# A change to a kernel

A Trainium2 kernel in raw Bass. Each change is traced through the code before it is run; then its result is given, and at the end why.

## The kernel

This version passes the check below. Parts that the changes do not touch are left out, as marked.

~~~python
from contextlib import ExitStack
import numpy as np
import concourse.bass as bass
from concourse import mybir
F32 = mybir.dt.float32
F32R = mybir.dt.float32r
F16 = mybir.dt.float16
BF16 = mybir.dt.bfloat16
U8 = mybir.dt.uint8
I32 = mybir.dt.int32
ALU = mybir.AluOpType
ACT = mybir.ActivationFunctionType
AX_X = mybir.AxisListType.X
P = 128
D = 512
KC = D // P
BATCH, SEQ = 16, 64
TOKENS = BATCH * SEQ
TILES = TOKENS // P
CTX = 512
MC = CTX // P
LN_EPS = 1e-5
SIGN_SHIFTS = (2.0 ** -4, 2.0 ** -5)
class Core:
    def __init__(self, nc):
        self.nc = nc
        self.sems = []
    def sbuf(self, stack, name, shape, dtype=F32):
        return stack.enter_context(self.nc.sbuf_tensor(name, shape, dtype))
    def psum(self, stack, name, shape, dtype=F32):
        return stack.enter_context(self.nc.psum_tensor(name, shape, dtype))
    def sem(self, stack, name):
        s = self.nc.alloc_semaphore(name)
        self.sems.append(s)
        return s
# ... lines 36 to 38 left out
        self.sems = []
class Front:
    def __init__(self, core, stack, tag):
        sb = lambda n, s, d=F32: core.sbuf(stack, f"{tag}_{n}", s, d)
# ... lines 43 to 45 left out
        self.xT_hi = sb("xT_hi", [P, KC, 2 * P], F32R)
        self.xT_lo = sb("xT_lo", [P, KC, 2 * P], F32R)
        self.stats_ok, self.var_ok, self.rstd_ok, self.xn_ok, self.xT_done, self.xhi_ok, self.xlo_ok = (
            core.sem(stack, f"{tag}_{n}") for n in ("stats_ok", "var_ok", "rstd_ok", "xn_ok", "xT_done", "xhi_ok", "xlo_ok"))
class HeadWeights:
    def __init__(self, core, stack, tag, m_hi, m_lo, wqT, wk_raw, wv_raw, wk_hi, wq_hi, wk_lo, wv_lo, io, scale):
        sb = lambda n, s, d=F32: core.sbuf(stack, f"{tag}_{n}", s, d)
        sem = lambda n: core.sem(stack, f"{tag}_{n}")
        self.core, self.io, self.scale = core, io, scale
        self.wk_raw, self.wv_raw, self.wqT = wk_raw, wv_raw, wqT
        self.wk_hi, self.wq_hi, self.wv_hi = wk_hi[:, :, :], wq_hi[:, :, :], m_hi[:, :, :]
        self.wk_lo, self.wq_lo, self.wv_lo = wk_lo[:, :, :], m_lo[:, :, :], wv_lo[:, :, :]
# ... lines 58 to 73 left out
    def load(self, sp):
        io, rows = self.io, lambda w: w.rearrange("(c p) n -> p c n", p=P)
# ... lines 76 to 103 left out
    def copy_queries(self, act, cs):
        for c in cs:
            act.wait_ge(self.prep_pe, 3 + c)
            act.copy(self.wq_hi[:, c, :], self.core.bank[self.G_BANK[c]][:, :]).then_inc(self.hi_ok, 1)
    def copy_raw(self, act, hi, raw):
        act.wait_ge(self.raw_in, 48)
        act.copy(hi, raw[:, :, :]).then_inc(self.hi_ok, 1)
# ... lines 111 to 120 left out
    def split_queries(self, dve, cs, made):
        for n, c in enumerate(cs):
            dve.wait_ge(self.hi_ok, made + n + 1)
            dve.tensor_tensor(self.wq_lo[:, c, :], self.core.bank[self.G_BANK[c]][:, :], self.wq_hi[:, c, :].bitcast(F32),
                              ALU.subtract).then_inc(self.lo_ok, 1)
    def split_raw(self, dve, lo, raw, hi, made):
# ... lines 127 to 133 stand in the diff
    PT = 2 * P
    with ExitStack() as st:
        sb = lambda n, s, d=F32: core.sbuf(st, f"{tag}_{n}", s, d)
        sem = lambda n: core.sem(st, f"{tag}_{n}")
        far = lambda n, s, d=F32, stack=st: stack.enter_context(nc.sbuf_tensor(f"{tag}_{n}", s, d, side="right"))
        if proj is None:
            with ExitStack() as early:
                vw_sb = far("vw", [P, KC, D], stack=early)
# ... lines 142 to 151 stand in the diff
            bq_sb = far("bq", [P, KC])
            bk_sb = far("bk", [P, KC])
# ... lines 154 to 163 left out
            clipped = [sb(f"clipped{s}", [P, CTX]) for s in range(2)]
            rowc = [sb(f"rowc{s}", [P, 2]) for s in range(2)]
        slot = lambda n, shape, d=F32: [sb(f"{n}{s}", shape, d) for s in range(2)]
        stats, mv, xn, xT_hi, xT_lo = front.stats, front.mv, front.xn, front.xT_hi, front.xT_lo
        qT = sb("qT", [P, KC, PT])
        e_sb = slot("e", [P, CTX])
# ... lines 170 to 177 stand in the diff
        cT, cN = context if context is not None else (slot("cT", [P, 2, KC, CTX]), slot("cN", [P, 2, MC, D]))
        bank = core.bank
        S_BANK = ET_BANK = AT_BANK = [0, 1]
        X_BANK = O_BANK = [2, 3]
        Q_BANK = [4, 5]
        AV_BANK = Y_BANK = [6, 7]
        M_BANK = [4, 5, 6, 7] if biases is None else [0, 1, 4, 5]
# ... lines 185 to 191 left out
        v_in = sem("value_weights_in")
# ... lines 193 to 201 left out
        vsplit = sem("vsplit")
# ... lines 203 to 216 left out
        aT_done = sem("aT_done")
        aT_ok = sem("aT_ok")
# ... lines 219 to 224 stand in the diff
        rows_v = ctx_rows.rearrange("(t b) (c p) d -> t p b c d", b=2, p=P)
        cols_v = ctx_cols.rearrange("(t b) (c p) m -> t p b c m", b=2, p=P)
        n_small = 2 if proj is not None else 3
        n_v = 2 if proj is not None else 1
        @block.sync
        def _(sp):
            if freed is not None:
                sp.wait_ge(*freed["weights"])
            for k in range(KC):
                for dst, src in ((qw_sb, qw), (kw_sb, kw)):
                    sp.dma_start(dst[:, k, :], src[k * P:(k + 1) * P, :]).then_inc(qk_in[k], 16)
                if k == 0 and x is not None:
                    tiles = x.rearrange("(t p) d -> p t d", p=P)
                    sp.dma_start(xres[:, 0:2, :], tiles[:, 0:2, :]).then_inc(first_x_in, 16)
                    sp.dma_start(ident[:, :], identity).then_inc(ident_in, 16)
            sp.dma_start(bias_sb[:, :], out_bias.partition_broadcast(P)).then_inc(small_in, 16)
            if context is not None:
                sp.dma_start(vw_sb[:, :, :], vw.rearrange("(c p) n -> p c n", p=P)).then_inc(v_in, 16)
            if proj is not None:
                sp.dma_start(mask_i[:, :], mask).then_inc(small_in, 16)
            else:
                sp.dma_start(bq_sb[:, :], biases[0]).then_inc(small_in, 16)
                sp.dma_start(bk_sb[:, :], biases[1]).then_inc(small_in, 16)
            if freed is not None:
                sp.wait_ge(*freed["context"])
# ... lines 250 to 254 left out
            if freed is not None:
                sp.wait_ge(*freed["rest"])
# ... lines 257 to 259 left out
            if context is None:
                sp.dma_start(vw_sb[:, :, :], vw.rearrange("(c p) n -> p c n", p=P)).then_inc(v_in, 16)
# ... lines 262 to 279 left out
        def _(pe):
# ... lines 281 to 321 left out
            def turn(i, last):
# ... lines 323 to 365 left out
                if proj is None:
                    for s in range(2):
                        pe.wait_ge(aT_ok, 2 * i + s + 1)
                        pe.wait_ge(vsplit, 2)
                        for n, (l, r) in enumerate(((aT_hi[s], v_hi), (aT_hi[s], v_lo), (aT_lo[s], v_hi))):
                            if n == 2:
                                pe.wait_ge(alo_ok, 2 * i + s + 1)
                            for k in range(KC):
                                mm = pe.matmul(bank[Y_BANK[s]][:, :], l[:, k, :], r[:, k, :],
                                               start=(n == 0 and k == 0), stop=(n == 2 and k == KC - 1))
                        mm.then_inc(y_done, 1)
                else:
                    if last and following is not None:
# ... lines 379 to 398 stand in the diff
            turn(TILES // 2 - 1, True)
        @block.scalar
        def _(act):
            act.preload_act_table(ACT.Exp)
            as_chunks = lambda ps: ps.rearrange("p (k n) -> p k n", k=KC)
            def copy_x(n, s):
                act.wait_ge(xT_done, 2 * n + s + 1)
                act.copy(xT_hi[:, :, s * P:(s + 1) * P], as_chunks(bank[X_BANK[s]][:, :])).then_inc(xhi_ok, 1)
            def copy_queries(n, half):
                act.wait_ge(q_done, 2 * n + half + 1)
                if proj is not None:
                    act.mul(qT[:, 2 * half:2 * half + 2, :], bank[Q_BANK[half]][:, :].rearrange("p (a n) -> p a n", a=2), scale).then_inc(qT_ok, 1)
                else:
                    for a in range(2):
                        c = 2 * half + a
                        ins = act.activation(qT[:, c, :], bank[Q_BANK[half]][:, a * PT:(a + 1) * PT], ACT.Identity,
                                             bias=u_col[:, c:c + 1], scale=scale)
                    ins.then_inc(qT_ok, 1)
            for c in range(KC):
                act.wait_ge(m_done, c + 1)
                act.copy(m_hi[:, c, :], bank[M_BANK[c]][:, :]).then_inc(m_hi_ok, 1)
            for s in range(2):
                copy_x(0, s)
            if proj is None:
                act.wait_ge(dve_prep, 1)
            for half in range(2):
                copy_queries(0, half)
# ... lines 426 to 432 stand in the diff
                    act.activation(e_sb[s][:, :], scores[:, :], ACT.Exp, bias=small[s][:, 0:1],
                                   accum_out=small[s][:, 1:2]).then_inc(e_ok, 1)
                    if s == 0 and (not last or following is not None):
                        for n in range(2):
                            copy_x(i + 1, n)
                    if proj is None:
                        act.wait_ge(eT_done, 2 * i + s + 1)
# ... lines 440 to 446 stand in the diff
                    act.wait_ge(av_done, 2 * i + s + 1)
                    act.wait_ge(rinv_ok, 2 * i + s + 1)
                    act.activation(a_sb[s][:, :], bank[AV_BANK[s]][:, :], ACT.Copy, scale=small[s][:, 2:3]).then_inc(a_ok, 1)
                    if s == 0 and last and following is not None:
# ... lines 451 to 469 stand in the diff
            def layernorm(first, n):
                for s in range(2):
                    dve.bn_stats(stats[:, s, :], xres[:, first + s, :]).then_inc(stats_ok, 1)
                dve.wait_ge(stats_ok, 2 * n + 2)
                dve.memset(core.spare[:, 0:1], 0.0)
                for s in range(2):
                    dve.bn_aggr(mv[:, s, 0:2], stats[:, s, :]).then_inc(var_ok, 1)
                dve.wait_ge(rstd_ok, 2 * n + 2)
                for s in range(2):
                    dve.tensor_scalar(xn[s][:, :], xres[:, first + s, :], mv[:, s, 0:1], mv[:, s, 3:4],
                                      ALU.subtract, ALU.mult).then_inc(xn_ok, 1)
            def split_x(n):
                for s in range(2):
                    dve.wait_ge(xhi_ok, 2 * n + s + 1)
                    at = slice(s * P, (s + 1) * P)
                    dve.tensor_tensor(xT_lo[:, :, at], as_chunks(bank[X_BANK[s]][:, :]), xT_hi[:, :, at].bitcast(F32),
                                      ALU.subtract).then_inc(xlo_ok, 1)
# ... lines 487 to 509 left out
            for c in range(KC):
                dve.wait_ge(m_hi_ok, c + 1)
                dve.tensor_tensor(m_lo[:, c, :], bank[M_BANK[c]][:, :], m_hi[:, c, :].bitcast(F32), ALU.subtract).then_inc(m_lo_ok, 1)
            split_x(0)
            if proj is None:
                dve.wait_ge(rows_done, 1)
                dve.tensor_scalar(w_row[:, :], bank[6][:, :], scale, None, ALU.mult)
                dve.tensor_scalar(u_col[:, :], bank[7][:, 0:KC], scale, None, ALU.mult)
                dve.tensor_scalar(row0[:, :], bank[7][:, KC:KC + 1], scale, None, ALU.mult).then_inc(dve_prep, 1)
                dve.wait_ge(dve_prep, 1)
# ... lines 520 to 530 stand in the diff
                        dve.tensor_scalar(clipped[s][:, :], bank[S_BANK[s]][:, :], rowc[s][:, 1:2], -clip,
                                          ALU.add, ALU.max).then_inc(clip_ok, 1)
                        dve.wait_ge(clip_ok, 4 * i + 2 * s + 1)
                        dve.tensor_scalar(clipped[s][:, :], clipped[s][:, :], clip, None, ALU.min).then_inc(clip_ok, 1)
# ... lines 535 to 539 left out
                    if s == 0 and (not last or following is not None):
                        split_x(i + 1)
                    if s == 0 and last and following is not None:
                        following.scale_square(dve)
                if first and proj is None:
                    dve.wait_ge(vsplit, 1)
                    dve.tensor_tensor(v_lo[:, :, :], vw_sb[:, :, :], v_hi[:, :, :].bitcast(F32), ALU.subtract).then_inc(vsplit, 1)
                for s in range(2):
                    dve.wait_ge(e_ok, 2 * i + s + 1)
                    dve.reciprocal(small[s][:, 2:3], small[s][:, 1:2]).then_inc(rinv_ok, 1)
                    if proj is not None:
                        dve.wait_ge(eT_done, 2 * i + s + 1)
# ... lines 552 to 578 stand in the diff
            def rstd(n):
                pool.wait_ge(var_ok, 2 * n + 2)
                pool.tensor_tensor(mv[:, :, 2], mv[:, :, 1], core.eps[:, 0:1].to_broadcast([P, 2]), ALU.add).then_inc(rstd_ok, 1)
                pool.wait_ge(rstd_ok, 2 * n + 1)
                pool.tensor_tensor(mv[:, :, 3], mv[:, :, 2], core.minus_half[:, 0:1].to_broadcast([P, 2]), ALU.pow).then_inc(rstd_ok, 1)
            if biases is not None:
                pool.wait_ge(small_in, 16 * n_small)
                pool.memset(ones[:, :], 1.0).then_inc(prep, 1)
                for n, (mix, weights, by) in enumerate(((q_mix, qw_sb, bk_sb), (k_mix, kw_sb, bq_sb))):
                    for k in range(KC):
# ... lines 589 to 592 left out
                        pool.tensor_scalar(part[:, :], weights[:, k, :], by[:, k:k + 1], None, ALU.mult).then_inc(mix_ok, 1)
# ... lines 594 to 602 left out
            if x is not None:
                pool.memset(core.minus_half[:, :], -0.5).then_inc(const_ok, 1)
                pool.memset(core.eps[:, :], LN_EPS).then_inc(const_ok, 1)
# ... lines 606 to 620 stand in the diff
    xres, ident = core.xres, core.ident
    HD = D // heads
    PT = 2 * P
# ... lines 624 to 626 left out
    with ExitStack() as st:
        sb = lambda n, s, d=F32: core.sbuf(st, f"{tag}_{n}", s, d)
        sem = lambda n: core.sem(st, f"{tag}_{n}")
        bq_col, bk_col, bk_spread, out_bias, spread = weights.bq_col, weights.bk_col, weights.bk_spread, weights.out_bias, weights.spread
        wk_hi, wq_hi, wv_hi = weights.wk_hi, weights.wq_hi, weights.wv_hi
        wk_lo, wq_lo, wv_lo = weights.wk_lo, weights.wq_lo, weights.wv_lo
        stats, mv, xn, xT_hi, xT_lo = front.stats, front.mv, front.xn, front.xT_hi, front.xT_lo
# ... lines 634 to 645 left out
        scales_in, sgn, out_scale = sign_scales
        s_abs = sb("s_abs", [P, 4])
        bank = core.bank
        K_BANK = [4, 5]
        Q_BANK = [0, 1]
        S_BANK = [[0, 1], [2, 3]]
        F_BANK = [4, 5]
        V_BANK = [6, 7]
# ... lines 654 to 688 left out
        as_chunks = lambda ps: ps.rearrange("p (k n) -> p k n", k=KC)
# ... lines 690 to 696 left out
        def _(pe):
# ... lines 698 to 749 left out
            def turn(i, first, last):
                if first:
                    pe.wait_ge(weights.lo_ok, 2 + KC)
                pe.wait_ge(xhi_ok, 2 * (FIRST + i) + 2)
                pe.wait_ge(xlo_ok, 2 * (FIRST + i) + 2)
                project_transposed(K_BANK, wk_hi, wk_lo, k_done)
                project_transposed(Q_BANK, wq_hi, wq_lo, q_done)
                pe.wait_ge(k0_ok, i + 1)
                pe.wait_ge(q_read, 2 * i + 1)
                scores(0, 0)
                pe.wait_ge(k1_ok, i + 1)
                pe.wait_ge(q_read, 2 * i + 2)
                scores(0, 1)
                if not first:
                    transpose_signs(i - 1)
                if not first:
                    pe.wait_ge(att_ok, 2 * i)
                project_values(0)
                scores(1, 0)
                scores(1, 1)
                project_values(1)
                if not last:
                    pe.wait_ge(e_ok, 4 * i + 2)
                    transpose_x(i + 1)
                if not first:
                    pe.wait_ge(flo_ok, 2 * i)
                transpose_weights(i, 0, 0)
                transpose_weights(i, 0, 1)
                transpose_weights(i, 1, 0)
                attend(i, 0)
                transpose_weights(i, 1, 1)
                attend(i, 1)
# ... lines 782 to 801 left out
            def turn(i, first, last):
                act.wait_ge(k_done, 2 * i + 1)
                for c in range(2):
                    for j in range(4):
                        ins = act.activation(k_diag[:, c, :, j, :],
                                             bank[K_BANK[0]][:, c * PT:(c + 1) * PT].rearrange("p (t n) -> p t n", n=SEQ),
                                             ACT.Identity, bias=bk_spread[:, c, j:j + 1], scale=spread[:, j:j + 1])
                ins.then_inc(k0_ok, 1)
                for g in range(2):
                    act.wait_ge(q_done, 2 * i + g + 1)
                    for a in range(2):
                        c = 2 * g + a
                        ins = act.activation(qT[:, c, :], bank[Q_BANK[g]][:, a * PT:(a + 1) * PT], ACT.Identity,
                                             bias=bq_col[:, c:c + 1])
                    ins.then_inc(q_read, 1)
                exponentials(i, 0, 0)
                exponentials(i, 0, 1)
                if not first:
                    for s in range(2):
                        act.wait_ge(fT_done, 2 * i + s - 1)
                        act.copy(fT_hi[:, :, bass.ts(2 * i + s - 2, P)], as_chunks(bank[F_BANK[s]][:, :])).then_inc(fhi_ok, 1)
                act.wait_ge(v_done, 2 * i + 1)
                if first:
                    act.wait_ge(set_ok, 1)
                for b in range(2):
                    for a in range(2):
                        v_pairs = bank[V_BANK[0]][SEQ * b:SEQ * (b + 1), :].rearrange("p (m a e) -> p m a e", a=2, e=HD)
                        ins = act.copy(v_diag[0][SEQ * a:SEQ * (a + 1), b, :, a, :], v_pairs[:, :, a, :])
                ins.then_inc(v0_ok, 1)
                exponentials(i, 1, 0)
                if not last:
                    copy_x(i + 1)
                exponentials(i, 1, 1)
# ... lines 835 to 953 left out
            def rstd(n):
                pool.wait_ge(var_ok, 2 * (FIRST + n) + 2)
                pool.tensor_tensor(mv[:, :, 2], mv[:, :, 1], core.eps[:, 0:1].to_broadcast([P, 2]), ALU.add).then_inc(rstd_ok, 1)
                pool.wait_ge(rstd_ok, 2 * (FIRST + n) + 1)
                pool.tensor_tensor(mv[:, :, 3], mv[:, :, 2], core.minus_half[:, 0:1].to_broadcast([P, 2]), ALU.pow).then_inc(rstd_ok, 1)
# ... lines 959 to 972 left out
            def turn(i, first, last, again=True):
                if not first:
                    normalise_signs(i - 1, again)
                for s in range(2):
                    pool.wait_ge(xn_ok, 2 * (FIRST + i) + s + 1)
                    pool.tensor_tensor(xres[:, 2 * i + s, :], xres[:, 2 * i + s, :], out_bias[:, :], ALU.add).then_inc(xb_ok, 1)
                if not last:
                    rstd(i + 1)
# ... lines 981 to 985 left out
def rotary_attention(core, tag, heads, wq, wk, wv, bq, bk, bv, scale, mask, rope, wo, bo, ahead):
# ... lines 987 to 989 left out
    F = heads * HD
    NB = F // D
    FC = F // P
    GROUPS = 4
    AB = FC // GROUPS
    PT = 2 * P
    PAIRS = heads // 2
    HB = D // HD
    TURNS = TILES // 2
    with ExitStack() as st:
        sb = lambda n, s, d=F32: core.sbuf(st, f"{tag}_{n}", s, d)
        sem = lambda n: core.sem(st, f"{tag}_{n}")
# ... lines 1002 to 1009 left out
        wq_lo, wk_lo, wv_lo = (w_lo[n] for n in "qkv")
        wo_lo = sb("wo_lo", [P, FC, D], F32R)
        aT_hi = sb("aT_hi", [P, FC, P], F32R)
        aT_lo = sb("aT_lo", [P, FC, P], F32R)
        wq_hi, wk_hi, wv_hi = (sb(f"w{n}_hi", [P, KC, F], F32R) for n in "qkv")
# ... lines 1015 to 1021 left out
        xT_hi = sb("xT_hi", [P, KC, PT], F32R)
        xT_lo = sb("xT_lo", [P, KC, PT], F32R)
# ... lines 1024 to 1038 left out
        bank = core.bank
        S_BANK = [[0, 1], [2, 3]]
        PROJ_BANK = [4, 5, 0, 1]
        PT_BANK = [4, 5]
        V_BANK = [[6, 7], [0, 1]]
        AV_BANK = [6, 7]
        AT_BANK = [[0, 1], [4, 5]]
# ... lines 1046 to 1077 left out
        aT_ok = sem("aT_ok")
        alo_ok = sem("alo_ok")
# ... lines 1080 to 1083 left out
        block = st.enter_context(nc.Block())
# ... lines 1085 to 1098 left out
        as_chunks = lambda ps: ps.rearrange("p (k n) -> p k n", k=4)
# ... lines 1100 to 1224 left out
        def _(act):
# ... lines 1226 to 1239 left out
            def turn(i, first):
                for m, (done, read, col, by) in enumerate(((k_done, k_read, bk_col, 1.0), (q_done, q_read, bq_col, scale))):
                    for g in range(GROUPS):
                        act.wait_ge(done, GROUPS * i + g + 1)
                        if 4 * m + g > 0:
                            act.wait_ge(prod_ok, 8 * i + 4 * m + g)
                        for a in range(2):
                            c = g + GROUPS * a
                            ins = act.activation(pair[:, a, :], bank[PROJ_BANK[g]][:, a * PT:(a + 1) * PT], ACT.Identity,
                                                 bias=col[:, c:c + 1], scale=by)
                        ins.then_inc(read, 1)
                        if first and g % 2 == 1:
                            split_piece((2 + m) * NB + g // 2)
                def copy_weights(s):
                    for n in range(2):
                        act.wait_ge(pT_done, 4 * i + 2 * s + n + 1)
                        act.copy(pT[n][:, :, :], as_chunks(bank[PT_BANK[n]][:, :])).then_inc(pT_ok, 1)
                def copy_outputs(s):
                    act.wait_ge(aT_done, 2 * i + s + 1)
                    for n in range(NB):
                        act.copy(aT_hi[:, 4 * n:4 * n + 4, :], as_chunks(bank[AT_BANK[s][n]][:, :])).then_inc(aT_ok, 1)
                for s in range(2):
                    for n in range(2):
                        act.wait_ge(max_ok, 4 * i + 2 * s + n + 1)
                        for j in range(8):
                            h = 8 * n + j
                            ins = act.activation(e_sb[n][:, j * SEQ:(j + 1) * SEQ], bank[S_BANK[s][n]][:, j * SEQ:(j + 1) * SEQ], ACT.Exp,
                                                 bias=nmax[s][:, h:h + 1], accum_out=total[s][:, h:h + 1])
                        ins.then_inc(e_ok, 1)
                    copy_weights(s)
                copy_x(i + 1)
                copy_outputs(0)
                copy_outputs(1)
# ... lines 1273 to 1276 left out
        def _(dve):
            def layernorm(first, n):
                for s in range(2):
                    dve.bn_stats(stats[:, s, :], xres[:, first + s, :]).then_inc(stats_ok, 1)
                dve.wait_ge(stats_ok, 2 * n + 2)
                dve.memset(core.spare[:, 0:1], 0.0)
                for s in range(2):
                    dve.bn_aggr(mv[:, s, 0:2], stats[:, s, :]).then_inc(var_ok, 1)
                dve.wait_ge(rstd_ok, 2 * n + 2)
                for s in range(2):
                    dve.tensor_scalar(xn[s][:, :], xres[:, first + s, :], mv[:, s, 0:1], mv[:, s, 3:4],
                                      ALU.subtract, ALU.mult).then_inc(xn_ok, 1)
# ... lines 1289 to 1308 left out
            def copy_values(i, s, banks=range(NB)):
                for n in banks:
                    dve.wait_ge(v_done, NB * (2 * i + s) + n + 1)
                    for b in range(2):
                        for a in range(2):
                            half = slice(SEQ * b, SEQ * (b + 1))
                            pairs = lambda ap: ap.rearrange("p (m a e) -> p m a e", a=2, e=HD)[:, :, a, :]
                            dst = v_diag[SEQ * a:SEQ * (a + 1), b, n * HB // 2:(n + 1) * HB // 2, a, :]
                            ins = dve.tensor_tensor(dst, pairs(bank[V_BANK[s][n]][half, :]), pairs(bv_row[half, n * D:(n + 1) * D]), ALU.add)
# ... lines 1318 to 1333 left out
            def split_outputs(i, s):
                for n in range(NB):
                    dve.wait_ge(aT_ok, NB * (2 * i + s) + n + 1)
                    ins = dve.tensor_tensor(aT_lo[:, 4 * n:4 * n + 4, :], as_chunks(bank[AT_BANK[s][n]][:, :]),
# ... lines 1338 to 1343 left out
            def turn(i, first):
# ... lines 1345 to 1347 left out
                def spread_keys(s, g):
                    if 4 * s + g >= 2:
                        dve.wait_ge(s_done, 8 * i + 4 * s + g - 1)
                    for a in range(AB):
                        ins = dve.tensor_tensor(
# ... lines 1353 to 1356 left out
                for n in range(2 * GROUPS):
# ... lines 1358 to 1365 left out
                    for t in range(2):
                        ins = dve.tensor_tensor(flat(prods[t]), flat(pair[:, :, :]), table(t), ALU.mult)
# ... lines 1368 to 1402 left out
        def _(pool):
            def rstd(n):
                pool.wait_ge(var_ok, 2 * n + 2)
                pool.tensor_tensor(mv[:, :, 2], mv[:, :, 1], core.eps[:, 0:1].to_broadcast([P, 2]), ALU.add).then_inc(rstd_ok, 1)
                pool.wait_ge(rstd_ok, 2 * n + 1)
                pool.tensor_tensor(mv[:, :, 3], mv[:, :, 2], core.minus_half[:, 0:1].to_broadcast([P, 2]), ALU.pow).then_inc(rstd_ok, 1)
            rstd(0)
            pool.memset(v_diag[:, :, :, :, :], 0.0).then_inc(set_ok, 1)
            pool.wait_ge(small_in, 16 * n_small)
            with pool.Fori(0, TURNS) as i:
# ... lines 1413 to 1415 left out
                for n in range(2 * GROUPS):
                    dst = (kT if n < GROUPS else qT)[:, n % GROUPS, :, :]
                    pool.wait_ge(prod_ok, 8 * i + n + 1)
# ... lines 1419 to 1425 stand in the diff
    HC = H // P
    HALVES = 2
    HT = TOKENS // HALVES
    RAW = KC
    with ExitStack() as st:
        sb = lambda n, s, d=F32: core.sbuf(st, f"{tag}_{n}", s, d)
        sem = lambda n: core.sem(st, f"{tag}_{n}")
        w1_sb = sb("w1", [P, HC, HC, P], BF16)
        w2_sb = sb("w2", [P, HC, D], BF16)
        raw = [bits[:, n, :] for n in range(RAW)]
        a_hi = sb("a_hi", [P, HC, HT], F16)
        a_lo = sb("a_lo", [P, HC, HT], F16)
        with ExitStack() as early:
# ... lines 1439 to 1444 left out
        rstd = sb("rstd", [P, 2])
# ... lines 1446 to 1533 left out
        def _(dve):
# ... lines 1535 to 1540 left out
            def split_last():
                for s in range(2):
                    dve.wait_ge(xhi_ok, s + 1)
                    at = slice((TILES - 2 + s) * P, (TILES - 1 + s) * P)
                    dve.tensor_tensor(xT_lo[:, :, at], x_bank[s][:, :].rearrange("p (k n) -> p k n", k=KC), xT_hi[:, :, at],
                                      ALU.subtract).then_inc(xlo_ok, 1)
            for half in range(HALVES):
                for layer in range(2):
# ... lines 1549 to 1552 left out
                    with dve.Fori(0, HC // 2) as i:
                        for s in range(2):
# ... lines 1555 to 1557 left out
                            dve.tensor_tensor(lo[:, 2 * i + s, :], act32[s][:, :], hi[:, 2 * i + s, :], ALU.subtract).then_inc(hlo_ok, 1)
# ... lines 1559 to 1565 left out
        def _(pool):
# ... lines 1567 to 1572 left out
            pool.tensor_tensor(rstd[:, :], var[:, :], core.minus_half[:, 0:1].to_broadcast([P, 2]), ALU.pow).then_inc(rstd_ok, 1)
            for f in range(HC):
                if f < 4:
                    pool.wait_ge(h_done, 4 * f + 3)
                else:
                    pool.wait_ge(h_done, HC + f - 3)
                pool.wait_ge(raw_in[f % RAW], 16 * (f // RAW + 1))
                pool.tensor_scalar(w1_sb[:, f, :, :], raw[f % RAW].rearrange("p (k f) -> p k f", k=HC), 2.0, -1.0,
                                   ALU.mult, ALU.add).then_inc(w1_ok, 1)
            for n in range(W2_RAW):
                pool.wait_ge(raw_in[n], 16 * (HC // RAW + 1))
# ... lines 1584 to 1589 stand in the diff
    xres, ident = core.xres, core.ident
    I = w_gate.shape[0]
# ... lines 1592 to 1597 left out
    with ExitStack() as st:
        sb = lambda n, s, d=F32: core.sbuf(st, f"{tag}_{n}", s, d)
        sem = lambda n: core.sem(st, f"{tag}_{n}")
        with ExitStack() as early:
            xn = core.sbuf(early, f"{tag}_xn", [P, TILES, D])
# ... lines 1603 to 1619 left out
        rstd = sb("rstd", [P, TILES])
# ... lines 1621 to 1674 left out
        block = st.enter_context(nc.Block())
# ... lines 1676 to 1796 left out
        def _(dve):
# ... lines 1798 to 1887 left out
            for t in range(TILES):
                at = slice(t * P, (t + 1) * P)
                dve.wait_ge(hr_a, t + 1)
                dve.tensor_scalar(inner_q[:, :, at], inner[:, :, at], ROUND - QMAX - 1.0, ROUND, ALU.max, ALU.subtract).then_inc(hr_b, 1)
# ... lines 1892 to 1898 left out
        def _(pool):
            pool.wait_ge(var_ok, TILES + 1)
            pool.tensor_tensor(rstd[:, :], var[:, :], expo[:, :], ALU.pow).then_inc(rstd_ok, 1)
# ... lines 1902 to 1911 left out
def program(nc, io):
    with ExitStack() as stack:
        core = Core(nc)
        core.xres = core.sbuf(stack, "xres", [P, TILES, D])
        core.ident = core.sbuf(stack, "ident", [P, P])
        core.minus_half = core.sbuf(stack, "minus_half", [P, 1])
        core.eps = core.sbuf(stack, "eps", [P, 1])
        core.stats = core.sbuf(stack, "stats", [P, TILES, 6])
        core.spare = core.sbuf(stack, "spare", [P, 8])
        core.bank = [core.psum(stack, f"bank{n}", [P, D]) for n in range(8)]
        core.identity_b = io["identity_b"]
        core.spread = io["spread"]
        rows = lambda w: w.rearrange("(c p) n -> p c n", p=P)
        sign_stack = ExitStack()
        phases = ExitStack()
        with ExitStack() as queries_weights:
# ... lines 1928 to 1942 stand in the diff
            sign_inputs = tuple(sign_stack.enter_context(nc.sbuf_tensor(f"f0_{n}", [P, KC, TOKENS], F16, side="right"))
                                for n in ("xT_hi", "xT_lo"))
            sgn, out_scale, scales_in = (sign_stack.enter_context(nc.sbuf_tensor(f"f0_{n}", [P, width], F32, side="right"))
                                         for n, width in (("sgn", 2), ("out_scale", 1), ("scales_in", 3)))
# ... lines 1947 to 1953 stand in the diff
        with ExitStack() as st:
            left = lambda n, s, d=F32: core.sbuf(st, f"x1_{n}", s, d)
            context = [[left(f"{n}{s}", [P, 2, KC, CTX]) for s in range(2)] for n in ("cT", "cN")]
            right = lambda stack, n, s, d=F32: stack.enter_context(nc.sbuf_tensor(f"x1_{n}", s, d, side="right"))
            with ExitStack() as early:
                qw, kw = (right(early, n, [P, KC, D]) for n in ("qw", "kw"))
            outputs = [[right(st, f"{n}{s}", [P, KC, P], F32R) for s in range(2)] for n in ("aT_hi", "aT_lo")]
# ... lines 1961 to 1963 left out
            cross_attention(core, block, "x1", front, qw, kw, m_hi, m_lo, io["ctx_rows"], io["ctx_cols"], io["x1_qw"], io["x1_kw"],
                            io["x1_vw"], io["x1_vb"], float(1.0 / np.sqrt(D).astype(np.float32)), biases=(io["x1_qb"], io["x1_kb"]),
                            clip=100.0, ahead=[(rows(io[f"s1_w{n}"]), on_chip[n][:, :, :]) for n in "kq"], context=context, outputs=outputs, freed=freed)
# ... lines 1967 to 1972 left out
def layout(inp):
# ... lines 1974 to 1983 left out
    io = {
# ... lines 1985 to 2021 left out
OUT = "out_0_dram"
def kernel(**inputs):
# ... lines 2024 to 2027 left out
    io = {n: nc.dram_tensor(f"in_{n}_dram", a.shape, mybir.dt.from_np(a.dtype), kind="ExternalInput").ap() for n, a in arrays.items()}
    io["out"] = nc.dram_tensor(OUT, (TOKENS, D), F32, kind="ExternalOutput").ap()
# ... lines 2030 to 2032 left out
~~~

## The check

Each version is built for the chip and then run in the instruction-level simulator with its race detector on. The run must end, and the outputs must be finite and agree with the reference within bounds. A version can fail by a data race, a semaphore race, a deadlock, NaN or inf, wrong values, a read of memory that it has not written, or a refusal by the build. The simulator fills memory that was never written with NaN and refuses most reads of bytes that still belong to an earlier tile.

## Change 1, to the kernel above

~~~diff
--- before.py
+++ after.py
@@ -127,7 +127,7 @@
         dve.wait_ge(self.hi_ok, made)
         dve.tensor_tensor(lo, raw[:, :, :], hi.bitcast(F32), ALU.subtract).then_inc(self.lo_ok, 1)
 def cross_attention(core, block, tag, front, qw_sb, kw_sb, m_hi, m_lo, ctx_rows, ctx_cols, qw, kw, vw, out_bias, scale, mask=None, proj=None,
-                    biases=None, clip=None, ahead=(), x=None, identity=None, following=None, context=None, outputs=None, freed=None):
+                    biases=None, clip=None, ahead=(), x=None, identity=None, following=None, spare_weights=None, context=None, outputs=None, freed=None):
     nc = core.nc
     xres, ident = core.xres, core.ident
     HALF = D // 2
@@ -142,10 +142,12 @@
             v_lo = far("v_lo", [P, KC, D], F32R)
             v_hi = sb("v_hi", [P, KC, D], F32R)
         else:
-            vw_sb = sb("vw", [P, KC, D])
+            with ExitStack() as early:
+                vw_sb, proj_sb = (core.sbuf(early, f"{tag}_{n}", [P, KC, D]) for n in ("vw", "proj"))
+            v_lo, p_lo = (sb(n, [P, KC, D], F32R) for n in ("v_lo", "p_lo"))
+            v_hi, p_hi = spare_weights
         bias_sb = (sb if proj is not None else far)("bias", [P, D])
         if proj is not None:
-            proj_sb = sb("proj", [P, KC, D])
             mask_i = sb("mask_i", [P, MC], I32)
             mask_sb = sb("mask", [P, MC])
         else:
@@ -170,8 +172,11 @@
         eT = slot("eT", [P, MC, P])
         a_sb = slot("a", [P, D])
         if proj is not None:
-            aT = slot("aT", [P, KC, P])
-            o_sb = slot("o", [P, 2, HALF])
+            aT_hi = slot("aT_hi", [P, KC, P], F32R)
+            aT_lo = slot("aT_lo", [P, KC, P], F32R)
+            o_sb = slot("o", [P, KC, 2, SEQ])
+            o_hi = slot("o_hi", [P, KC, 2 * SEQ], F32R)
+            o_lo = slot("o_lo", [P, KC, 2 * SEQ], F32R)
         else:
             aT_hi, aT_lo = outputs
         small = slot("small", [P, 4])
@@ -219,6 +224,9 @@
         alo_ok = sem("alo_ok")
         o_done = sem("o_done")
         o_ok = sem("o_ok")
+        v_lo_ok = sem("value_lo_ok")
+        ohi_ok = sem("o_hi_ok")
+        olo_ok = sem("o_lo_ok")
         y_done = sem("y_done")
         xb_ok = sem("xb_ok")
         x_ok = sem("x_ok")
@@ -379,20 +387,23 @@
                         pe.wait_ge(xlo_ok, 2 * i + 4)
                     for s in range(2):
                         pe.wait_ge(aT_ok, 2 * i + s + 1)
-                        pe.wait_ge(v_in, 16 * n_v)
-                        for b in range(2):
+                        pe.wait_ge(v_lo_ok, 1)
+                        for n, (l, r) in enumerate(((aT_hi[s], v_hi), (aT_hi[s], v_lo), (aT_lo[s], v_hi))):
+                            if n == 2:
+                                pe.wait_ge(alo_ok, 2 * i + s + 1)
                             for k in range(KC):
-                                for h in range(2):
-                                    mm = pe.matmul(bank[O_BANK[s]][SEQ * h:SEQ * (h + 1), b * HALF:(b + 1) * HALF],
-                                                   aT[s][:, k, SEQ * b:SEQ * (b + 1)], vw_sb[:, k, h * HALF:(h + 1) * HALF],
-                                                   start=(k == 0), stop=(k == KC - 1))
+                                mm = pe.matmul(bank[O_BANK[s]][:, :], l[:, k, :], r[:, k, :],
+                                               start=(n == 0 and k == 0), stop=(n == 2 and k == KC - 1))
                         mm.then_inc(o_done, 1)
                     for s in range(2):
-                        pe.wait_ge(o_ok, 2 * i + s + 1)
-                        for k in range(KC):
-                            for b in range(2):
-                                mm = pe.matmul(bank[Y_BANK[s]][SEQ * b:SEQ * (b + 1), :], o_sb[s][:, b, SEQ * k:SEQ * (k + 1)],
-                                               proj_sb[:, k, :], start=(k == 0), stop=(k == KC - 1))
+                        pe.wait_ge(ohi_ok, 2 * i + s + 1)
+                        pe.wait_ge(v_lo_ok, 2)
+                        for n, (l, r) in enumerate(((o_hi[s], p_hi), (o_hi[s], p_lo), (o_lo[s], p_hi))):
+                            if n == 2:
+                                pe.wait_ge(olo_ok, 2 * i + s + 1)
+                            for k in range(KC):
+                                mm = pe.matmul(bank[Y_BANK[s]][:, :], l[:, k, :], r[:, k, :],
+                                               start=(n == 0 and k == 0), stop=(n == 2 and k == KC - 1))
                         mm.then_inc(y_done, 1)
             with pe.Fori(0, TILES // 2 - 1) as i:
                 turn(i, False)
@@ -426,7 +437,7 @@
             if proj is None:
                 act.wait_ge(v_in, 16 * n_v)
                 act.copy(v_hi[:, :, :], vw_sb[:, :, :]).then_inc(vsplit, 1)
-            def turn(i, last):
+            def turn(i, last, first=False):
                 for s in range(2):
                     act.wait_ge(max_ok, 2 * i + s + 1)
                     scores = bank[S_BANK[s]] if proj is not None else clipped[s]
@@ -440,7 +451,10 @@
                         act.copy(eT[s][:, :, :], as_chunks(bank[ET_BANK[s]][:, :])).then_inc(eT_ok, 1)
                 if not last:
                     copy_queries(i + 1, 0)
-                elif following is not None:
+                if first and proj is not None:
+                    act.wait_ge(v_in, 16 * n_v)
+                    act.copy(v_hi[:, :, :], vw_sb[:, :, :]).then_inc(vsplit, 1)
+                if last and following is not None:
                     following.copy_queries(act, (0, 1))
                     following.copy_raw(act, following.wk_hi, following.wk_raw)
                 for s in range(2):
@@ -451,19 +465,23 @@
                         following.copy_queries(act, (2, 3))
                 for s in range(2):
                     act.wait_ge(aT_done, 2 * i + s + 1)
-                    dst = aT[s] if proj is not None else aT_hi[s]
-                    act.copy(dst[:, :, :], as_chunks(bank[AT_BANK[s]][:, :])).then_inc(aT_ok, 1)
+                    act.copy(aT_hi[s][:, :, :], as_chunks(bank[AT_BANK[s]][:, :])).then_inc(aT_ok, 1)
                     if s == 0 and not last:
                         copy_queries(i + 1, 1)
+                if first and proj is not None:
+                    act.copy(p_hi[:, :, :], proj_sb[:, :, :]).then_inc(vsplit, 1)
                 if proj is not None:
                     for s in range(2):
                         act.wait_ge(o_done, 2 * i + s + 1)
-                        act.copy(o_sb[s][:, :, :], bank[O_BANK[s]][:, :].rearrange("p (b n) -> p b n", b=2)).then_inc(o_ok, 1)
+                        for h in range(2):
+                            for b in range(2):
+                                ins = act.copy(o_sb[s][SEQ * h:SEQ * (h + 1), :, b, :],
+                                               bank[O_BANK[s]][SEQ * b:SEQ * (b + 1), h * HALF:(h + 1) * HALF].rearrange("p (k n) -> p k n", k=KC))
+                        ins.then_inc(o_ok, 1)
                         if s == 0 and last and following is not None:
                             following.copy_raw(act, following.wv_hi, following.wv_raw)
-            with act.Fori(0, TILES // 2 - 1) as i:
-                turn(i, False)
-            turn(TILES // 2 - 1, True)
+            for i in range(TILES // 2):
+                turn(i, i == TILES // 2 - 1, first=i == 0)
         @block.vector
         def _(dve):
             as_chunks = lambda ps: ps.rearrange("p (k n) -> p k n", k=KC)
@@ -520,11 +538,8 @@
                 row_constants(0)
             if x is not None:
                 dve.wait_ge(rest_x_in, 16)
+            layernorm(2, 1)
             def turn(i, last, first=False):
-                if not last:
-                    layernorm(2 * i + 2, i + 1)
-                elif following is not None:
-                    layernorm(0, i + 1)
                 for s in range(2):
                     if proj is None:
                         dve.wait_ge(s_done, 2 * i + s + 1)
@@ -552,27 +567,43 @@
                         dve.tensor_tensor(eT[s][:, :, :], as_chunks(bank[ET_BANK[s]][:, :]),
                                           mask_sb[:, :].rearrange("p (k o) -> p k o", o=1).to_broadcast([P, MC, P]),
                                           ALU.mult).then_inc(eT_ok, 1)
+                if first and proj is not None:
+                    dve.wait_ge(vsplit, 1)
+                    dve.tensor_tensor(v_lo[:, :, :], vw_sb[:, :, :], v_hi[:, :, :].bitcast(F32), ALU.subtract).then_inc(v_lo_ok, 1)
                 if last and following is not None:
                     following.keep_bias(dve)
                     following.split_queries(dve, (0, 1), 0)
                     following.split_raw(dve, following.wk_lo, following.wk_raw, following.wk_hi, 3)
                     following.split_queries(dve, (2, 3), 3)
-                    following.split_raw(dve, following.wv_lo, following.wv_raw, following.wv_hi, 6)
                 if proj is None:
                     if not last:
                         row_constants(i + 1)
+                for s in range(2):
+                    dve.wait_ge(aT_ok, 2 * i + s + 1)
+                    dve.tensor_tensor(aT_lo[s][:, :, :], as_chunks(bank[AT_BANK[s]][:, :]),
+                                      aT_hi[s][:, :, :].bitcast(F32), ALU.subtract).then_inc(alo_ok, 1)
+                if first and proj is not None:
+                    dve.wait_ge(vsplit, 2)
+                    dve.tensor_tensor(p_lo[:, :, :], proj_sb[:, :, :], p_hi[:, :, :].bitcast(F32), ALU.subtract).then_inc(v_lo_ok, 1)
+                if proj is not None:
                     for s in range(2):
-                        dve.wait_ge(aT_ok, 2 * i + s + 1)
-                        dve.tensor_tensor(aT_lo[s][:, :, :], as_chunks(bank[AT_BANK[s]][:, :]),
-                                          aT_hi[s][:, :, :].bitcast(F32), ALU.subtract).then_inc(alo_ok, 1)
+                        dve.wait_ge(o_ok, 2 * i + s + 1)
+                        rows = o_sb[s][:, :, :, :].rearrange("p k b n -> p k (b n)")
+                        dve.tensor_copy(o_hi[s][:, :, :], rows).then_inc(ohi_ok, 1)
+                        dve.wait_ge(ohi_ok, 2 * i + s + 1)
+                        dve.tensor_tensor(o_lo[s][:, :, :], rows, o_hi[s][:, :, :].bitcast(F32), ALU.subtract).then_inc(olo_ok, 1)
+                if last and following is not None:
+                    following.split_raw(dve, following.wv_lo, following.wv_raw, following.wv_hi, 6)
+                if i + 2 < TILES // 2:
+                    layernorm(2 * i + 4, i + 2)
+                elif following is not None and not last:
+                    layernorm(0, i + 2)
                 for s in range(2):
                     dve.wait_ge(y_done, 2 * i + s + 1)
                     dve.wait_ge(xb_ok, 2 * i + s + 1)
                     dve.tensor_tensor(xres[:, 2 * i + s, :], bank[Y_BANK[s]][:, :], xres[:, 2 * i + s, :], ALU.add).then_inc(x_ok, 1)
-            turn(0, False, first=True)
-            with dve.Fori(1, TILES // 2 - 1) as i:
-                turn(i, False)
-            turn(TILES // 2 - 1, True)
+            for i in range(TILES // 2):
+                turn(i, i == TILES // 2 - 1, first=i == 0)
             dve.wait_ge(x_ok, TILES + 2)
         @block.gpsimd
         def _(pool):
@@ -606,15 +637,15 @@
                 pool.wait_ge(const_ok, 2)
             rstd(0)
             pool.wait_ge(small_in, 16 * n_small)
+            rstd(1)
             def turn(i, last):
-                if not last or following is not None:
-                    rstd(i + 1)
                 for s in range(2):
                     pool.wait_ge(xn_ok, 2 * i + s + 1)
                     pool.tensor_tensor(xres[:, 2 * i + s, :], xres[:, 2 * i + s, :], bias_sb[:, :], ALU.add).then_inc(xb_ok, 1)
-            with pool.Fori(0, TILES // 2 - 1) as i:
-                turn(i, False)
-            turn(TILES // 2 - 1, True)
+                if i + 2 < TILES // 2 or (following is not None and not last):
+                    rstd(i + 2)
+            for i in range(TILES // 2):
+                turn(i, i == TILES // 2 - 1)
         return x_ok
 def head_attention(core, block, tag, heads, front, weights, x_done, sign_weights, sign_inputs, sign_scales):
     nc = core.nc
@@ -1419,7 +1450,7 @@
                     pool.tensor_tensor(dst[:, 0, :], prods[0][:, 0, :], prods[1][:, 1, :], ALU.subtract)
                     pool.tensor_tensor(dst[:, 1, :], prods[1][:, 0, :], prods[0][:, 1, :], ALU.add).then_inc(rope_ok, 1)
                 rstd(i + 1)
-def sign_mlp(core, block, tag, w0_sb, bits, xT_hi, xT_lo, w1, w2, sgn, out_scale, bits_read):
+def sign_mlp(core, block, tag, w0_sb, bits, xT_hi, xT_lo, w1, w2, sgn, out_scale, bits_read, finished):
     nc = core.nc
     xres, ident = core.xres, core.ident
     H = w1.shape[0] * P
@@ -1584,6 +1615,7 @@
                 k = H // D
                 pool.tensor_scalar(w2_sb[:, k * n:k * n + k, :], raw[n].rearrange("p (k f) -> p k f", k=k), 2.0, -1.0,
                                    ALU.mult, ALU.add).then_inc(w2_ok, 1)
+            nc.clear_and_free_semaphores(finished)
         return {"weights": (h_done, 3 * HC), "context": (h_done, 4 * HC), "rest": (y_read, TILES + 2)}
 def quantized_ffn(core, tag, w_gate, w_up, w_down, clips, out):
     nc = core.nc
@@ -1928,15 +1960,22 @@
             shared = lambda n, s, d=F32: core.sbuf(queries_weights, n, s, d)
             wqT = shared("s0_wqT", [P, KC, D])
             with ExitStack() as early:
-                qw, kw, wk_raw, wv_raw = (core.sbuf(early, n, [P, KC, D]) for n in ("x0_qw", "x0_kw", "s0_wk_raw", "s0_wv_raw"))
+                cT0 = core.sbuf(early, "x0_cT0", [P, 2, KC, CTX])
+                wk_raw, wv_raw, qw, kw = (core.sbuf(early, n, [P, KC, D]) for n in ("s0_wk_raw", "s0_wv_raw", "x0_qw", "x0_kw"))
             wk_hi, wq_hi, wk_lo, wv_lo = (shared(f"s0_{n}", [P, KC, D], F32R) for n in ("wk_hi", "wq_hi", "wk_lo", "wv_lo"))
+            spare_weights = [shared(f"x0_{n}", [P, KC, D], F32R) for n in ("v_hi", "p_hi")]
             m_hi, m_lo = (shared(f"x0_{n}", [P, KC, D], F32R) for n in ("m_hi", "m_lo"))
             front = Front(core, queries_weights, "x0")
             weights = HeadWeights(core, queries_weights, "s0", m_hi, m_lo, wqT, wk_raw, wv_raw, wk_hi, wq_hi, wk_lo, wv_lo, io, 32 ** -0.5)
+            context_stack = ExitStack()
+            context = [[cT0, core.sbuf(context_stack, "x0_cT1", [P, 2, KC, CTX])],
+                       [core.sbuf(context_stack, f"x0_cN{s}", [P, 2, MC, D]) for s in range(2)]]
             block = phases.enter_context(nc.Block())
             x_done = cross_attention(core, block, "x0", front, qw, kw, m_hi, m_lo, io["ctx_rows"], io["ctx_cols"],
                                      io["x0_qw"], io["x0_kw"], io["x0_vw"], io["x0_pb"], (D // 8) ** -0.5, mask=io["mask"],
-                                     proj=io["x0_pw"], x=io["x"], identity=io["identity"], following=weights)
+                                     proj=io["x0_pw"], x=io["x"], identity=io["identity"], following=weights, spare_weights=spare_weights,
+                                     context=context)
+            context_stack.close()
             hidden = io["f0_w0"].shape[3]
             w0, upper = (sign_stack.enter_context(nc.sbuf_tensor(f"f0_{n}", [P, KC, hidden], dtype, side="right"))
                          for n, dtype in (("w0", BF16), ("upper_bits", U8)))
@@ -1947,7 +1986,8 @@
             lower = queries_weights.enter_context(nc.sbuf_tensor("f0_lower_bits", [P, KC, hidden], U8, side="right"))
             bits_read = head_attention(core, block, "s0", 16, front, weights, x_done, (io["f0_w0"], upper, lower, w0, io["f0_scales"]),
                                        sign_inputs, (scales_in, sgn, out_scale))
-        freed = sign_mlp(core, block, "f0", w0, upper, *sign_inputs, io["f0_w1"], io["f0_w2"], sgn, out_scale, bits_read)
+        finished, core.sems = core.sems, []
+        freed = sign_mlp(core, block, "f0", w0, upper, *sign_inputs, io["f0_w1"], io["f0_w2"], sgn, out_scale, bits_read, finished)
         sign_stack.close()
         held = ExitStack()
         on_chip = {n: core.sbuf(held, f"s1_w{n}_ahead", [P, KC, 2 * D]) for n in "kq"}
~~~

### Trace

1. Hunks in order.
 - Signature: `spare_weights` added.
 - Weights: `vw_sb`, `proj_sb` sit in an `early` stack; `v_lo`, `p_lo` take those bytes; `v_hi`, `p_hi` come from the caller.
 - Slots: `aT_hi/aT_lo`, reshaped `o_sb`, and `o_hi/o_lo`.
 - Semaphores: `v_lo_ok`, `ohi_ok`, `olo_ok`.
 - PE: O (banks 2,3) and Y (banks 6,7) become three-pass F32R groups.
 - ACT: splits of `v_hi`, `p_hi`; four quadrant copies into `o_sb`; Python loop.
 - DVE: `layernorm` moved one turn earlier; low parts added; `wv` split moved; Python loop.
 - Pool: `rstd` moved likewise.
 - `sign_mlp`: `nc.clear_and_free_semaphores(finished)` ends the Pool code.
 - `program`: `cT0` and the raw weights laid out anew; context passed to x0; `core.sems` split.

2. Early-stack layout, in KiB after `wqT`. First set: `cT0` 0-16, `wk_raw` 16-24, `wv_raw` 24-32, `qw` 32-40, `kw` 40-48. Second set: `wk_hi` 0-8, `wq_hi` 8-16, `wk_lo` 16-24, `wv_lo` 24-32, `v_hi` 32-40, `p_hi` 40-48, then `m_hi`, `m_lo`. So `v_hi` lies on `qw` and `p_hi` on `kw`. ACT passes `act.wait_ge(m_done, c + 1)` for all four chunks before turn 0, and the products that read `qw`/`kw` feed those banks. The overwrites come later on the same ACT queue, which the Trainium skill's PSUM page calls strict FIFO.

3. Can `wk_hi`/`wq_hi` destroy `cT0` while it is read? ACT writes them in turn 3 after `act.wait_ge(max_ok, 2 * i + s + 1)` for s=0 and 1, that is 7 and 8. Slot 0's last scores (tile 6) precede `max_ok` 7. Closed by that wait.

4. `v_lo` over `vw`: ACT waits `v_in` 32, copies `v_hi`, `vsplit` becomes 1; DVE waits 1 and subtracts in place, same bytes and element size. `p_hi` raises `vsplit` to 2, DVE waits 2, then writes `p_lo`. In x0 only ACT raises `vsplit`. With context given, the first `if context is not None` loads `vw`, and the later `if context is None` load drops out, so it is loaded once. The `proj` load is in left-out lines; `n_v = 2` still expects it.

5. Algebra. The old O bank held rows (h,t) and columns (b,n). The new one holds rows (b,t), columns (h,k,j). The copy puts O[64b+t, 256h+64k+j] in `o_sb[64h+t, k, b, j]`; the viewed shapes are [64,4,64] on both sides. Y contracts (h,t) per k with `proj[:, k, :]`, giving row 64b+j. That equals the old sum. The 64-partition shift on ACT has the same form as the `v_diag` copies, with starts at 0 and 64.

6. Reuse across turns. PE turn i waits `alo_ok`, `ohi_ok`, `olo_ok` at 2i+s+1 before finishing Y. ACT's next write to `o_sb[s]` needs `o_done` 2i+s+3, which PE issues after Y of turn i, and matmuls complete in order per the TensorE page. So DVE's reads of `o_sb` and PE's reads of `o_hi` are over. Banks 0,1 are read by DVE for `aT_lo`; PE's `alo_ok` wait stands before the next turn's scores. Banks 2,3: PE no longer waits `o_ok`, but `ohi_ok` follows DVE's wait on `o_ok`.

7. Deadlock in turn 0? DVE writes `eT` before waiting `vsplit` 1; ACT's `v_hi` copy follows `copy_queries(1, 0)`, which needs `split_x(1)`, already issued in DVE's first loop. `p_hi` follows the aT copies; DVE then makes `p_lo`, then handles O. PE's Y waits `v_lo_ok` 2. No cycle. In turn 3, `wv_hi` is copied after `o_done` 7, which needs DVE's `aT_lo`; the `wv` split now stands after that and after O. `hi_ok` runs 2, 3, 5, 6 as the splits expect.

8. LayerNorm order. DVE: `layernorm(2, 1)`, then n=2, 3, 4 at the ends of turns 0, 1, 2. Pool: `rstd(0)`, `rstd(1)`, bias for tiles 0,1, `rstd(2)`, and so on to `rstd(4)` in turn 2. Turn 2 of Pool waits `xn_ok` 5 and 6, made by n=2 in DVE turn 0. `xn` is rewritten for n+1 only after `split_x(n)` has waited `xhi_ok`, hence after its transposes. `layernorm(0, 4)` reads tiles 0,1, finished by DVE in turn 0. x1 stops at n=3 on both engines.

9. Space, in bytes. `xres` 16384, `ident` 512, small about 250, `wqT` 8192, the shared block 65536, front 12288 plus small: about 103,200. Context: 49152. Inside: `v_lo/p_lo` 16384, bias 2048, qT, e, eT, a 4096 each, aT pairs 8192, o, o_hi, o_lo 4096 each: 55296. Sum about 207,650, with about 3 KiB for the head weights' own rows near 210,850. The SBUF page gives about 208 KiB, 212,992 bytes. It fits by these figures, though some head-weight tiles are in left-out lines.

10. The semaphore clear. Pool's waits before it reach `h_done` 28 and `raw_in`, which follow x0's and s0's work; f0's own semaphores, including those returned in `freed`, are not in `finished`. Could x1 receive a freed semaphore and raise it before the clear? x1 shares the block; SP there waits `h_done` 3·HC, which orders it after PE, not expressly after Pool's clear. Work behind `rstd` is behind Pool's queue and so after the clear. Early x1 increments (`qk_in`, M preparation) are not, if their semaphores are recycled ones. Which numbers the allocator returns is not printed, so this stays open as a risk, not a proven failure.

11. s0's buffers now overlie x0's context and `o_*`. `x_done` comes after Y, thus after their last readers; PE's order covers ACT's `k_diag`. Other s0 waits are in left-out lines.

12. Weighing: data flow, values and waits close. The riskiest new data access is `wk_hi`/`wq_hi` over `cT0`, closed by the `max_ok` waits. The open doubt is the semaphore clear without a signal to SP, then space. Nothing printed makes a failure certain, so a pass is forecast with moderate confidence.

Verdict before the run: it passes the check (chance of passing: 62 in 100).

### Result

The version failed with a semaphore race.

~~~text
SemaphoreRace: SP (I-3718) increments semaphore 107:x1_qk_weights_in0 from 0 to 16 but is not ordered after Pool (I-3714), which cleared it: on hardware the increment may land before that and be discarded.
~~~

## Trying a fix

Step 10 found this fault. SP's first x1 load raises the recycled semaphore 107, `x1_qk_weights_in0`, from 0 to 16, and in x1's SP code only the wait for `h_done` at `3 * HC` precedes it. Pool's clear raises nothing afterwards. SP and x1's other engines need a signal that follows it: the last `w2_ok`.

~~~diff
--- before.py
+++ after.py
@@ -239,4 +239,5 @@
             if freed is not None:
                 sp.wait_ge(*freed["weights"])
+                sp.wait_ge(*freed["cleared"])
             for k in range(KC):
                 for dst, src in ((qw_sb, qw), (kw_sb, kw)):
@@ -1613,9 +1614,11 @@
             for n in range(W2_RAW):
                 pool.wait_ge(raw_in[n], 16 * (HC // RAW + 1))
+                if n == W2_RAW - 1:
+                    nc.clear_and_free_semaphores(finished)
                 k = H // D
                 pool.tensor_scalar(w2_sb[:, k * n:k * n + k, :], raw[n].rearrange("p (k f) -> p k f", k=k), 2.0, -1.0,
                                    ALU.mult, ALU.add).then_inc(w2_ok, 1)
-            nc.clear_and_free_semaphores(finished)
-        return {"weights": (h_done, 3 * HC), "context": (h_done, 4 * HC), "rest": (y_read, TILES + 2)}
+        return {"weights": (h_done, 3 * HC), "context": (h_done, 4 * HC), "rest": (y_read, TILES + 2),
+                "cleared": (w2_ok, HC // (H // D))}
 def quantized_ffn(core, tag, w_gate, w_up, w_down, clips, out):
     nc = core.nc
~~~

The clear now precedes Pool's last `w2_ok` increment, and SP waits for that count, 16 // 4 = 4, before its first x1 load. Work behind the second weight matrix is likely ordered by the same signal. The Pool wait on the last raw piece still precedes the clear, so no cycle appears. Risks are an early x1 increment that follows neither signal, an old use not ordered before the clear, and faults that the first message hid. A pass is more likely than not. Chance of passing: 77 in 100.

The patched version passed the check.

The run confirms that the patched version has no race or deadlock under the check; it was not run on a chip. The fault is cured, since SP now waits for an increment behind the clear. Neither hunk was tested alone, so the need for both is unproven. "16 // 4 = 4" takes an unprinted `HC`, but the quotient is `D // P`, 4. The forecast guessed at the order of other x1 work.

## Why change 1 failed

An increment of a recycled semaphore must be ordered after the clear of that semaphore. The message states that rule, and the Trainium skill's architecture page says that engines synchronize only through semaphores, so Pool's queue order alone tells SP nothing. Before the change no printed line of `sign_mlp` cleared semaphores; the change adds the clear that the message names as Pool's. On a chip a discarded 16 would leave any wait on that semaphore short and could hang the run; whether timing allows it is not run.

The trace in hindsight. Step 10 reached the right place and then let it go, closing on "Which numbers the allocator returns is not printed". The call is named `clear_and_free_semaphores`, `core.sem` calls `nc.alloc_semaphore`, and x1 allocates semaphores afterwards, so reuse was the natural reading. The gap itself was printed.

Step 12 then ranked this below a pass although no printed line ordered the pair. Step 10's "`h_done` 28" also presumes that `HC` is 16: the printed wait is `HC + f - 3`, whose last value is `2 * HC - 4`, and the number behind `HC` is not printed. The pass of the patched version shows no second fault behind the first.

To carry over. Where a change clears and frees semaphores mid-kernel, list the later semaphores that may take a freed number. Each increment of one by another engine, or by a DMA that another engine issues, must be reached, by a chain of waits, from a signal that follows the clear; an increment by the clearing engine itself, issued after the clear, already stands behind it in its queue. A clear with no signal after it and ahead of the reuse gives the other engines no such chain.
